# State-space sequence mixers with gated normalisation and feed-forward refinement

A Trainium2 kernel in Tile, and a series of changes to it. Each change is traced through the code, then its result is given.

Each `mixer` call walks groups of `GC` = 2 chunks of 128 tokens, and `front` prepares the next group while `chunk` works on the current one. TensorE forms projections, decay sums and products in 2 KiB PSUM banks, ScalarE applies the table functions, and VectorE and GpSimd do the elementwise work. The squares needed for the output normalisation are collected in two `sq` tiles per chunk, and `tail` projects and normalises that chunk while the next one has already begun. Small steps wait in the lists `small` and `later_on` and are issued between the larger ones. The order between engines comes from the reads and writes of each tile, and each tag's `bufs` count limits how many of its tiles are live.

## The inputs

The reference program's inputs, by name, type and shape:

~~~text
L0_attn_a_x: float32 [4, 1024, 512]
L0_attn_a_in_proj_w: float32 [2192, 512]
L0_attn_a_conv_w: float32 [1152, 4]
L0_attn_a_conv_b: float32 [1152]
L0_attn_a_dt_bias: float32 [16]
L0_attn_a_A_log: float32 [16]
L0_attn_a_D: float32 [16]
L0_attn_a_norm_w: float32 [1024]
L0_attn_a_out_proj_w: float32 [512, 1024]
L0_attn_b_in_proj_w: float32 [512, 2368]
L0_attn_b_conv_w: float32 [1280, 4]
L0_attn_b_conv_b: float32 [1280]
L0_attn_b_A_log: float32 [64]
L0_attn_b_D: float32 [64]
L0_attn_b_dt_bias: float32 [64]
L0_attn_b_norm_w: float32 [1024]
L0_attn_b_out_proj_w: float32 [1024, 512]
L0_ffn_in_gamma: float32 [512]
L0_ffn_in_beta: float32 [512]
L0_ffn_agg_w: float32 [512, 512]
L0_ffn_agg_b: float32 [512]
L0_ffn_pn_gamma: float32 [512]
L0_ffn_pn_beta: float32 [512]
L0_ffn_d1_w: float32 [512, 2048]
L0_ffn_d1_b: float32 [2048]
L0_ffn_d2_w: float32 [2048, 512]
L0_ffn_d2_b: float32 [512]
L0_ffn_bc_w: float32 [512, 512]
L0_ffn_bc_b: float32 [512]
L0_ffn_gate_w: float32 [512, 512]
L0_ffn_gate_b: float32 [512]
L0_ffn_out_gamma: float32 [512]
L0_ffn_out_beta: float32 [512]
~~~

## The kernel

This version passes the check below. Parts that the changes do not touch are left out, as marked.

~~~python
from contextlib import ExitStack
import concourse.bass as bass
import concourse.tile as tile
from concourse import mybir
from concourse.masks import make_identity
from concourse._compat import with_exitstack
F32 = mybir.dt.float32
BF16 = mybir.dt.bfloat16
F16 = mybir.dt.float16
AF = mybir.ActivationFunctionType
ALU = mybir.AluOpType
PSUM = bass.MemoryType.PSUM
P = 128
GC = 2
GT = GC * P
D = 512
KD = D // P
E = 1024
KE = E // P
FF = 2048
KF = FF // P
TAPS = 4
HIST = TAPS - 1
A_MIN = -200.0
A_SCALE = 2.0**-40
A_LOG_MAX = 88.0
A_ROUND = 1.5 * 2.0**15
LO_SCALE = 2.0**10
LOG_TERMS = [0.24393907, 0.21398561, 0.28620207, 0.3999871, 0.6666668, 2.0]
MASKED = -(2.0**15)
class Mixer:
    def __init__(self, name, heads, state, c_at, mup_z, mup_conv, eps, norm_after_gate):
        self.name = name
        self.heads = heads
# ... lines 35 to 48 left out
MIX_A = Mixer("a", 16, 64, (KE, 64), 1.0, 1.0, 1e-6, True)
MIX_B = Mixer("b", 64, 128, (KE + 1, 0), 0.25, 0.5, 1e-5, False)
# ... lines 51 to 88 left out
):
    nc = tc.nc
    NB, S, _ = x.shape
    NCH = S // P
    NT = NB * NCH
    const = ctx.enter_context(tc.tile_pool(name="const", bufs=1))
    xp = ctx.enter_context(tc.tile_pool(name="xp", bufs=6, reuse_waits="tile"))
    dr = ctx.enter_context(tc.tile_pool(name="dr", bufs=1, space=bass.MemoryType.DRAM))
    wts = ctx.enter_context(tc.tile_pool(name="wts", bufs=1))
    pp = ctx.enter_context(tc.tile_pool(name="pp", bufs=2, reuse_waits="tile"))
# ... lines 99 to 101 left out
    for part in ("a", "b"):
        streams.append([dr.tile([P, D], F32, tag=f"x{part}{i}", name=f"x{part}{i}") for i in range(NT)])
    streams.append([out_rows[i] for i in range(NT)])
    def load_x(src, i, name):
        t = xp.tile([P, D], F32, tag="x", name=name)
        nc.sync.dma_start(t, src[i])
        return t
    def load_big(tag, shape, src, name, parts):
        t = wts.tile(shape, F32, tag=tag, name=name)
        v = src.rearrange("(k p) n -> p k n", p=P)
        for i, (k0, k1, n0, n1) in enumerate(parts):
            eng = nc.sync if i % 2 == 0 else nc.gpsimd
            eng.dma_start(t[:, k0:k1, n0:n1], v[:, k0:k1, n0:n1])
        return t
    first_x = [load_x(x_rows, i, f"x_first{i}") for i in range(GC)]
    ident = const.tile([P, P], F32, tag="ident", name="ident")
    make_identity(nc, ident)
    ones = const.tile([P, P], F32, tag="ones", name="ones")
    nc.vector.memset(ones, 1.0)
    le = const.tile([P, P], F32, tag="le", name="le")
# ... lines 122 to 124 left out
    gt = const.tile([P, P], F32, tag="gt", name="gt")
# ... lines 126 to 128 left out
    later = const.tile([P, P], BF16, tag="later", name="later")
    nc.vector.tensor_scalar(later, le, 1.0, -MASKED, ALU.subtract, ALU.mult)
    ident16 = const.tile([P, P], BF16, tag="ident16", name="ident16")
    nc.vector.tensor_copy(ident16, ident)
    neg_half = const.tile([P, 1], F32, tag="neg_half", name="neg_half")
    nc.vector.memset(neg_half, -0.5)
    def rsqrt(v):
        nc.gpsimd.tensor_tensor(v, v, neg_half[: v.shape[0]], ALU.pow)
    def layer_stats(pool, src, eps, tag, name, out=None):
        n = src.shape[0]
        st = pool.tile([P, 6], F32, tag=f"st_{tag}", name=f"st_{name}")
        nc.vector.bn_stats(st[:n], src)
        mv = pool.tile([P, 2], F32, tag=f"mv_{tag}", name=f"mv_{name}") if out is None else out
        nc.vector.bn_aggr(mv[:n], st[:n])
        nc.vector.tensor_scalar_add(mv[:n, 1:2], mv[:n, 1:2], eps)
        rsqrt(mv[:n, 1:2])
        return mv[:n]
    def normalize(dst, src, mv):
        nc.vector.tensor_scalar(dst, src, mv[:, 0:1], mv[:, 1:2], ALU.subtract, ALU.mult)
    def mixer(m, in_w, conv_w, conv_b, dt_bias, A_log, Dv, norm_w, out_w, src, dst, first, stats, last_step=None):
        NH, HD, N = m.heads, m.head, m.state
        HB = 4
        HT = P // HD
        HALF = NH // 2
        CT = max(HD, 32)
        CG = P // CT
        HC = CT // HD
        HW = 2 * HC - 1
        TS = NH // 16
        HP = max(NH, 32)
        LB = 4
        SH = P // N
        SW = E // SH
        NE = 2 * NH + NH // SH
        def state_at(half):
            return (slice(half * N, half * N + N), slice(0, 512)) if SH == 2 else (slice(0, N), slice(half * 512, half * 512 + 512))
        stack = ExitStack()
        with stack:
            wk = stack.enter_context(tc.tile_pool(name=f"wk_{m.name}", bufs=1, reuse_waits="tile"))
            sm = stack.enter_context(tc.tile_pool(name=f"sm_{m.name}", bufs=2, reuse_waits="tile"))
            p_mm = stack.enter_context(tc.tile_pool(name=f"mm_{m.name}", bufs=7, space=PSUM))
            p_y = stack.enter_context(tc.tile_pool(name=f"y_{m.name}", bufs=1, space=PSUM))
            dram = stack.enter_context(tc.tile_pool(name=f"cs_{m.name}", bufs=2, space=bass.MemoryType.DRAM))
            def mm(name):
                return p_mm.tile([P, 512], F32, tag="mm", name=name)
            cuts = [(m.z0, 256), (m.bc0, m.cols), (m.h0, m.h0 + 512), (m.h0 + 512, m.bc0), (256, m.h0)]
            w_in = load_big(
                "w1", [P, KD, m.cols], in_w, f"w_in_{m.name}", [(0, KD, n0, n1) for n0, n1 in cuts]
            )
            cw = wk.tile([P, m.tiles, TAPS], F32, tag="cw", name=f"cw_{m.name}")
            nc.sync.dma_start(cw, conv_w)
            cb = wk.tile([P, m.tiles], F32, tag="cb", name=f"cb_{m.name}")
            nc.sync.dma_start(cb, conv_b)
            nw = wk.tile([P, KE], F32, tag="nw", name=f"nw_{m.name}")
            nc.sync.dma_start(nw, norm_w)
            dtb = wk.tile([P, NH], F32, tag="dtb", name=f"dtb_{m.name}")
            nc.sync.dma_start(dtb, dt_bias.partition_broadcast(P))
            Ab = wk.tile([P, NH], F32, tag="Ab", name=f"Ab_{m.name}")
            nc.sync.dma_start(Ab, A_log.partition_broadcast(P))
            Dc = wk.tile([P, KE], F32, tag="Dc", name=f"Dc_{m.name}")
            d_heads = Dv.rearrange("(e h) -> h e", h=HT)
            for h in range(HT):
                nc.sync.dma_start(
                    Dc[h * HD : (h + 1) * HD, :], d_heads[h : h + 1, :].to_broadcast([HD, KE])
                )
            w_out = load_big("w2", [P, KE, D], out_w, f"w_out_{m.name}", [(0, KE, 0, D)])
            nc.vector.tensor_scalar_mul(cw, cw, 0.5 * m.mup_conv)
            nc.vector.tensor_scalar_mul(cb, cb, 0.5)
            nc.vector.tensor_scalar_min(Ab, Ab, A_LOG_MAX)
            nc.scalar.activation(Ab, Ab, AF.Exp)
            nc.vector.tensor_scalar_mul(Ab, Ab, -A_SCALE)
            for e in range(KE):
                nc.vector.tensor_scalar_mul(w_out[:, e, :], w_out[:, e, :], nw[:, e : e + 1])
            hdts = [
                wk.tile([P, NH // HC, HW, HD], F32, tag=f"hdt{i}", name=f"hdt_{m.name}_{i}") for i in range(2)
            ]
            if HC > 1:
                for t in hdts:
                    nc.gpsimd.memset(t, 0.0)
            eye = ident.rearrange("p (r w) -> p r w", w=32)
            flags = wk.tile([P, 2 * HB + 3], F32, tag="flags", name=f"flags_{m.name}")
            for i, at in enumerate(
                [slice(2 + h + 10 * lo, 7 + h + 10 * lo, 4) for lo in (0, 1) for h in range(HB)]
                + [slice(10 * lo, 10 * lo + 2) for lo in (0, 1)]
                + [slice(20, 21)]
            ):
                nc.vector.tensor_reduce(flags[:, i : i + 1], eye[:, :, at], mybir.AxisListType.XY, ALU.add)
            heads4, first2, row20 = flags[:, :HB], flags[:, 2 * HB : 2 * HB + 1], flags[:, 2 * HB + 2 :]
            nc.vector.scalar_tensor_tensor(
                heads4, flags[:, HB : 2 * HB], 1.0 / LO_SCALE, heads4, ALU.mult, ALU.add
            )
            nc.vector.scalar_tensor_tensor(
                first2, flags[:, 2 * HB + 1 : 2 * HB + 2], 1.0 / LO_SCALE, first2, ALU.mult, ALU.add
            )
            pasts, sums = [], []
            for i in range(2):
                past = wk.tile([P, TS, P], F16, tag=f"past{i}", name=f"past_{m.name}_{i}")
                nc.vector.tensor_scalar_mul(
                    past.rearrange("p t s -> p (t s)"), first2.to_broadcast([P, TS * P]), -1.0
                )
                nc.vector.tensor_scalar(past[:, :, 64:], past[:, :, 64:], row20, None, ALU.add)
                upto = wk.tile([P, TS, HB, P], F16, tag=f"upto{i}", name=f"upto_{m.name}_{i}")
                for t in range(TS):
                    nc.vector.tensor_copy(upto[:, t], heads4.unsqueeze(2).to_broadcast([P, HB, P]))
                    nc.vector.scalar_tensor_tensor(
                        upto[:, t, :, :64],
                        row20.unsqueeze(1).to_broadcast([P, HB, 64]),
                        MASKED,
                        upto[:, t, :, :64],
                        ALU.mult,
                        ALU.add,
                    )
                pasts.append(past)
                sums.append(upto)
            sign = wk.tile([P, 1], F32, tag="sign", name=f"sign_{m.name}")
            nc.vector.memset(sign, -1.0)
# ... lines 245 to 247 left out
            def catch_up():
                while later_on:
                    later_on.pop(0)()
            small = []
            def large(*args, **kw):
                nc.tensor.matmul(*args, **kw)
                if small:
                    small.pop(0)()
            def finish(part):
                while any(p is part for p, _ in pending):
                    small.pop(0)()
            pending = []
            def defer(part, steps, first=False):
                runs = []
                for n, step in enumerate(steps):
                    last = n == len(steps) - 1
                    if last:
                        pending.append((part, None))
                    def run(step=step, last=last):
                        step()
                        if last:
                            pending[:] = [p for p in pending if p[0] is not part]
                    runs.append(run)
                small[:] = runs + small if first else small + runs
            class Group:
                def __init__(self, b, g):
                    self.b, self.g = b, g
                    self.tag = f"{m.name}_{b}_{g}"
                    self.xs = []
                    self.early = {}
                    for c in range(GC):
                        i = b * NCH + g * GC + c
                        self.xs.append(first[i] if i < len(first) else load_x(src, i, f"x_{self.tag}_{c}"))
                    tiles = [b * NCH + g * GC + c for c in range(GC)]
                    self.steps = [] if last_step is None else [last_step(i, x) for i, x in zip(tiles, self.xs)]
            def norm(f, prev):
                tag = f.tag
                mv = sm.tile([P, GC, 3], F32, tag="mv_x", name=f"mv_{tag}")
                def measure(c):
                    st = sm.tile([P, 6], F32, tag="st_x", name=f"st_{tag}_{c}")
                    nc.vector.bn_stats(st, f.xs[c])
                    nc.vector.bn_aggr(mv[:, c, 0:2], st)
                    nc.vector.tensor_scalar_add(mv[:, c, 1:2], mv[:, c, 1:2], 1e-5)
                    rsqrt(mv[:, c, 1:2])
# ... lines 292 to 305 left out
                for c in range(GC):
                    nc.vector.scalar_tensor_tensor(mv[:, c, 2:3], mv[:, c, 0:1], -1.0, mv[:, c, 1:2], ALU.mult, ALU.mult)
                    xn = wk.tile([P, D], F32, tag="xn", name=f"xn_{tag}_{c}", bufs=2)
# ... lines 309 to 314 left out
                xnT = f.xnT = wk.tile([P, KD, HIST + GT], F32, tag="xnT", name=f"xnT_{tag}", bufs=3)
# ... lines 316 to 319 left out
                def turn(c, k, tps={}):
                    if k == 0:
                        tps[c] = mm(f"tpx_{tag}_{c}")
                    nc.tensor.transpose(tps[c][:, k * P : (k + 1) * P], xns[c][:, k * P : (k + 1) * P], ident)
                    if k == KD - 1:
                        nc.scalar.copy(
                            xnT[:, :, HIST + c * P : HIST + (c + 1) * P], tps[c].rearrange("p (k t) -> p k t", k=KD)
                        )
                defer(xnT, [lambda c=c, k=k: turn(c, k) for c in range(GC) for k in range(KD)])
                yield
            def front(f, behind):
# ... lines 331 to 333 left out
                f.Bc = wk.tile([N, GT], F32, tag="Bc", name=f"Bc_{tag}", bufs=2)
                f.Cc = wk.tile([P, GT], F32, tag="Cc", name=f"Cc_{tag}", bufs=2)
                f.hs = []
                us = {}
                def convolve(j):
# ... lines 339 to 347 left out
                    u = us[j] = wk.tile([P, GT], F32, tag="u", name=f"u_{tag}_{j}", bufs=3)
# ... lines 349 to 355 left out
                def silu(j):
                    u = us.pop(j)
                    th = wk.tile([P, GT], F32, tag="th", name=f"th_{tag}_{j}", bufs=2)
# ... lines 359 to 369 left out
                    if j % 2 == 0:
                        f.hs.append(wk.tile([P, 2, GT], F32, tag="h", name=f"h_{tag}_{j}", bufs=8))
                    nc.vector.scalar_tensor_tensor(f.hs[-1][:, j % 2, :], th, 1.0, u, ALU.add, ALU.mult)
                v = sm.tile([P, GC, NH], F32, tag="v", name=f"v_{tag}", bufs=1)
                pds = []
                def project_dt(c, k):
                    if k == 0:
                        pds.append(mm(f"pd_{tag}_{c}"))
                    nc.tensor.matmul(
                        pds[c][:, :NH],
                        xnT[:, k, HIST + c * P : HIST + (c + 1) * P],
                        w_in[:, k, m.dt0 : m.dt0 + NH],
                        start=(k == 0),
                        stop=(k == KD - 1),
                    )
                    if k == KD - 1:
                        nc.vector.tensor_add(v[:, c, :], pds[c][:, :NH], dtb)
# ... lines 387 to 389 left out
                def gate(n):
# ... lines 391 to 403 left out
                    if q == 1:
                        tz = wk.tile([P, 512], F32, tag="t2k", name=f"tz_{tag}_{rr}", bufs=4)
                        nc.scalar.activation(tz, pz, AF.Tanh, scale=gc)
                        later_on.append(lambda: gated(pz, tz))
                def gated(pz, tz):
                    z = wk.tile([P, 2, GT], F32, tag="z", name=f"z_{tag}_{len(f.zs)}", bufs=7)
                    nc.vector.scalar_tensor_tensor(z.rearrange("p e t -> p (e t)"), tz, 1.0, pz, ALU.add, ALU.mult)
                    f.zs.append(z)
                def softplus():
                    finish(v)
                    dt = f.dt = sm.tile([P, GC, NH], F32, tag="dt", name=f"dt_{tag}")
# ... lines 415 to 417 left out
                    exu = wk.tile([P, 512], F32, tag="t2k", name=f"exu_{tag}", bufs=4)
# ... lines 419 to 434 left out
                    a = f.a = sm.tile([P, GC, NH], F32, tag="a", name=f"a_{tag}")
                    nc.vector.tensor_mul(a, dt, Ab.unsqueeze(1).to_broadcast([P, GC, NH]))
                    nc.vector.tensor_scalar(a, a, A_MIN * A_SCALE, 1.0 / A_SCALE, ALU.max, ALU.mult)
                    parts = wk.tile([P, 512], F32, tag="t2k", name=f"parts_{tag}", bufs=4)
# ... lines 439 to 456 left out
                    ncs = wk.tile([P, 512], F32, tag="t2k", name=f"ncs_{tag}", bufs=4)
                    two = wk.tile([P, 2, GT], F16, tag="two", name=f"two_{tag}")
# ... lines 459 to 461 left out
                    f.cs = dram.tile([GC, 2 * HP // 4, 2, 4, P], F16, tag="cs", name=f"csd_{tag}")
# ... lines 463 to 489 left out
            def heads_of(ap):
                return ap.rearrange("p (h d) -> p h d", d=HD)
            def over_head(ap, parts, n):
                return ap.unsqueeze(2).to_broadcast([parts, n, HD])
            def packed(t, n):
                return t[:, n, 0::2, :]
            def lay_sums(f, c):
                k = f.b * NCH + f.g * GC + c
                past, upto = pasts[k % 2], sums[k % 2]
                upto = upto.rearrange("(r w) t h l -> r w t h l", w=32)
                for i in range(2):
                    rows = f.cs[c, i * HP // 4 : (i * HP + NH) // 4].rearrange("(t r) j h l -> t r j h l", r=4)
                    for j in range(2):
                        nc.sync.dma_start(upto[:, 10 * i + j], rows[:, :, j].rearrange("t r h l -> r t h l"))
                    for r in range(4):
                        p0 = 32 * r + 10 * i + 2
                        nc.sync.dma_start(past[p0 : p0 + 2 * HB], rows[:, r].rearrange("t j h l -> (j h) t l"))
            state = {"S": None, "tail": iter(())}
            def tail(f, c, sqs):
                i = f.b * NCH + f.g * GC + c
                tag = f"{m.name}_{i}"
                cols = slice(c * P, (c + 1) * P)
                pout = mm(f"pout_{tag}")
                ssq = mm(f"ssq_{tag}")
                for e in range(KE):
                    on = dict(start=(e == 0), stop=(e == KE - 1))
                    nc.tensor.matmul(pout, f.hs[e // 2][:, e % 2, cols], w_out[:, e, :], **on)
                    if e >= KE - 2:
                        nc.tensor.matmul(
                            ssq[:, 0:1], sqs[0][:, e - KE + 2, :], ones[:, 0:1], start=(e == KE - 2), stop=(e == KE - 1)
                        )
                po = wk.tile([P, D], F32, tag="t2k", name=f"out_{tag}", bufs=4)
                rs = sm.tile([P, 1], F32, tag="rs", name=f"rs_{tag}", bufs=1)
                def leave():
                    nc.scalar.copy(po, pout)
                    nc.vector.tensor_scalar(rs, ssq[:, 0:1], 1.0 / E, m.eps, ALU.mult, ALU.add)
                    rsqrt(rs)
                later_on.append(leave)
                yield
                nc.vector.tensor_scalar_mul(rs, rs, gc)
                nc.vector.scalar_tensor_tensor(f.xs[c], po, rs, f.xs[c], ALU.mult, ALU.add)
                later_on.append(lambda: nc.scalar.dma_start(dst[i], f.xs[c]))
                layer_stats(sm, f.xs[c], 1e-5, "g", f"g{tag}", out=stats[:, i, 0:2])
                later_on.append(
                    lambda: nc.vector.scalar_tensor_tensor(
                        stats[:, i, 2:3], stats[:, i, 0:1], -1.0, stats[:, i, 1:2], ALU.mult, ALU.mult
                    )
                )
                yield
            def prologue(f, c):
# ... lines 540 to 561 left out
                def skip(half):
                    for e in range(4 * half, 4 * half + 4):
                        h = f.hs[e // 2][:, e % 2, cols]
                        nc.scalar.activation(h, h, AF.Identity, scale=Dc[:, e : e + 1])
                def sums_of(q):
# ... lines 567 to 585 left out
                    else:
                        nc.tensor.transpose(misc[:, P + NE : P + NE + N], f.Bc[:, cols], ident[:N, :N])
                        Gm = wk.tile([P, P], F32, tag="Gm", name=f"Gm_{tag}", bufs=2)
                        nc.vector.tensor_mul(Gm, misc[:, :P], le)
                        ea = sm.tile([P, NE], F32, tag="ea", name=f"ea_{tag}", bufs=2)
                        nc.scalar.activation(ea, misc[:, P : P + NE], AF.Exp)
                        Bt = wk.tile([P, N], F32, tag="Bt", name=f"Bt_{tag}", bufs=2)
# ... lines 593 to 597 left out
            def chunk(f, c, following):
                ci = f.g * GC + c
                i = f.b * NCH + ci
                tag = f"{m.name}_{i}"
                cols = slice(c * P, (c + 1) * P)
                begin, end = ci == 0, ci == NCH - 1
                hs, zs, a, Bc, Cc = f.hs, f.zs, f.a, f.Bc, f.Cc
                past, upto = pasts[i % 2], sums[i % 2]
                last = state["tail"]
                hdt = hdts[i % 2]
                finish(f)
                Gm, ea, Bt = f.early[c]
                el, er, et = ea[:, :NH], ea[:, NH : 2 * NH], ea[:, 2 * NH :]
                if c + 1 < GC:
                    defer(f, prologue(f, c + 1))
                def decays(t):
                    sg = [mm(f"seg_{tag}_{t}_{r}").rearrange("p (h l) -> p h l", h=HB) for r in range(4)]
                    for r in range(4):
                        for q in range(2):
                            at = slice(64 * q, 64 * q + 64)
                            nc.tensor.matmul(
                                sg[r][at, :, at],
                                ident16[at, at],
                                later[at, at].unsqueeze(1).to_broadcast([64, HB, 64]),
                                start=True,
                                stop=False,
                                skip_group_check=True,
                            )
                    for r in range(4):
                        rows = slice(32 * r, 32 * r + 21)
                        nc.tensor.matmul(
                            sg[r], past[rows, t, :], upto[rows, t], start=False, stop=True, skip_group_check=True
                        )
                    Ls = []
                    for r0 in (0, 2):
                        L = wk.tile([P, 2, HB, P], F32, tag="L", name=f"L_{tag}_{t}_{r0}", bufs=LB)
                        for r in range(2):
                            nc.scalar.activation(L[:, r], sg[r0 + r], AF.Exp)
                        Ls.append(L)
                    return Ls
                def weigh(Ls):
                    for L in Ls:
                        Lr = L.rearrange("p r h l -> p (r h) l")
                        nc.vector.tensor_mul(Lr, Lr, Gm.unsqueeze(1).to_broadcast([P, 2 * HB, P]))
                def inner(t, Ls, half, py, started):
                    for n in range(2 * HB):
                        if CG == 4:
                            u, cg = divmod(n, CG)
# ... lines 646 to 660 left out
                def from_state():
# ... lines 662 to 667 left out
                    for half, po in enumerate(pos):
                        tmp = wk.tile([P, 512], F32, tag="yo", name=f"yo_{tag}_{half}", bufs=2)
# ... lines 670 to 673 left out
                def open_y(half):
                    py = p_y.tile([P, 4, P], F32, tag="y", name=f"py_{tag}_{half}")
                    if not begin:
                        for q in range(4):
                            nc.tensor.matmul(
                                py[:, q, :],
                                tmps[half][:, q * P : (q + 1) * P],
                                ident,
                                start=(q == 0),
                                stop=False,
                                is_transpose=True,
                                skip_group_check=True,
                            )
                    return py, [not begin] * CG
                sqs = []
                def close_y(half, py):
                    sq = wk.tile([P, 4, P], F32, tag="sq", name=f"sq_{tag}_{half}", bufs=2)
                    for r in range(2):
# ... lines 692 to 694 left out
                        if not m.norm_after_gate:
                            nc.scalar.activation(sr, yh, AF.Square)
                        nc.gpsimd.tensor_mul(yh, yh, zs[half * 2 + r][:, :, cols])
                        if m.norm_after_gate:
                            later_on.append(
                                lambda sr=sr, yh=yh: nc.scalar.activation(sr, yh, AF.Square, scale=gc)
                            )
                    sqs.append(sq)
                def to_state():
# ... lines 704 to 706 left out
                    for q in range(2 // SH):
                        pst = mm(f"pst_{tag}_{q}")
                        for half in range(q, q + SH):
                            rows, hsl = state_at(half)
                            nc.tensor.matmul(
                                pst[rows],
                                Bt,
                                hdr[:, half * 512 : half * 512 + 512],
                                start=True,
                                stop=True,
                                skip_group_check=True,
                            )
                        if begin:
                            nc.vector.tensor_copy(Sp[:, hsl], pst)
                        else:
                            nc.vector.tensor_add(Sp[:, hsl], Sp[:, hsl], pst)
                    state["S"] = Sp
                state.pop("fold", lambda: None)()
                L0 = decays(0)
                next(last, None)
                if not begin:
                    from_state()
                if not end:
                    hdr = wk.tile([P, E], F32, tag="hdr", name=f"hdr_{tag}")
                    nc.gpsimd.tensor_mul(
                        hdr.rearrange("p (n u d) -> p n u d", u=HC, d=HD),
                        packed(hdt, slice(0, NH // HC)),
                        er.rearrange("p (n u) -> p n u", u=HC).unsqueeze(3).to_broadcast([P, NH // HC, HC, HD]),
                    )
                    if begin:
                        Sp = wk.tile([P, SW], F32, tag="S", name=f"S_{tag}")
                    else:
                        Sp = state["S"]
                        nc.gpsimd.tensor_mul(heads_of(Sp), heads_of(Sp), over_head(et, P, NH // SH))
                yield 2.0
                weigh(L0)
                if CG == 4:
# ... lines 744 to 762 left out
                    for half in range(2):
                        inner(2, L2, half, py, on)
                    yield 2.2
                    for half in range(2):
                        inner(3, L3, half, py, on)
                    close_y(1, py)
                else:
                    next(last, None)
                    yield 2.5
                    to_state()
                    yield 2.0
                    for half in range(2):
                        py, on = open_y(half)
                        inner(0, L0, half, py, on)
                        close_y(half, py)
                        yield 3.8
                if following is not None:
                    lay_sums(*following)
                def fold():
                    nc.vector.tensor_add(sqs[0], sqs[0], sqs[1])
                    nc.vector.tensor_add(sqs[0][:, :2], sqs[0][:, :2], sqs[0][:, 2:])
                state["fold"] = fold
                state["tail"] = tail(f, c, sqs)
                yield 2.4
            groups = [(b, g) for b in range(NB) for g in range(NCH // GC)]
            with tc.manual_schedule(
                engines={
# ... lines 790 to 794 left out
            ):
# ... lines 796 to 801 left out
                for n in range(len(groups)):
                    if n + 2 < len(groups):
                        fs.append(Group(*groups[n + 2]))
                    f, ahead, behind = (fs + [None, None])[n : n + 3]
                    pieces = front(ahead, behind) if ahead is not None else iter(())
                    due = 0.0
                    for c in range(GC):
                        following = (f, c + 1) if c + 1 < GC else (None if ahead is None else (ahead, 0))
                        for us in chunk(f, c, following):
                            due += us
# ... lines 812 to 819 left out
                            catch_up()
                    for _ in pieces:
                        catch_up()
                state.pop("fold")()
                for _ in state["tail"]:
                    catch_up()
    def ffn(r, src, dst, stats):
        CG = P // 32
        KQ = KF // CG
        stack = ExitStack()
        with stack:
            wk = stack.enter_context(tc.tile_pool(name=f"wk_f{r}", bufs=1, reuse_waits="tile"))
            sm = stack.enter_context(tc.tile_pool(name=f"sm_f{r}", bufs=4, reuse_waits="tile"))
            sgs = [dr.tile([P, D], F32, tag=f"sg{i}", name=f"sgd_{r}_{i}") for i in range(NT)] if dst is None else None
            p_tp = stack.enter_context(tc.tile_pool(name=f"tp_f{r}", bufs=2, space=PSUM))
            p_g = stack.enter_context(tc.tile_pool(name=f"g_f{r}", bufs=2, space=PSUM))
            p_t = stack.enter_context(tc.tile_pool(name=f"t_f{r}", bufs=2, space=PSUM))
            p_c = stack.enter_context(tc.tile_pool(name=f"c_f{r}", bufs=2, space=PSUM))
            def row(src, tag, parts=P, pool=wk):
                t = pool.tile([parts, D], F32, tag=tag, name=f"{tag}_{r}", bufs=1)
                nc.gpsimd.dma_start(t, src.partition_broadcast(parts))
                return t
            def col(src, tag, n):
                t = wk.tile([P, n], F32, tag=tag, name=f"{tag}_{r}")
                nc.sync.dma_start(t, src)
                return t
            d2_rows = d2_w.rearrange("(s r) n -> s r n", s=2)
            w_d2b = wk.tile([P, KF // 2, D], F32, tag="d2b_w", name=f"d2b_w_{r}")
            w_agg = wk.tile([P, KD, D], F32, tag="aggbc", name=f"agg_{r}")
            gw = wk.tile([P, KD, D], F32, tag="gw", name=f"gw_{r}")
            nc.gpsimd.dma_start(gw, gate_w.rearrange("(k p) n -> p k n", p=P))
            gb = row(gate_b, "gb")
            ing, inb = col(in_gamma, "ing", KD), col(in_beta, "inb", KD)
            agb, d2b = row(agg_b, "agb", NB), row(d2_b, "d2b", NB)
            png, pnb = col(pn_gamma, "png", KD), col(pn_beta, "pnb", KD)
            d1b = col(d1_b, "d1b", KF)
            nc.sync.dma_start(w_agg, agg_w.rearrange("(k p) n -> p k n", p=P))
            w_d1 = load_big("w1", [P, KD, FF], d1_w, f"d1_{r}", [(0, KD, q * D, (q + 1) * D) for q in range(FF // D)])
            w_d2 = [load_big("w2", [P, KF // 2, D], d2_rows[0], f"d2a_{r}", [(0, KE, 0, D)])]
            nc.gpsimd.dma_start(w_d2b, d2_rows[1].rearrange("(k p) n -> p k n", p=P))
            w_d2.append(w_d2b)
            gam, bet, bcb = row(out_gamma, "gam", pool=pp), row(out_beta, "bet", pool=pp), row(bc_b, "bcb", NB)
            def spread(ap):
                return ap.unsqueeze(2).to_broadcast([P, ap.shape[1], NB])
            def zero_columns(tag, n):
                t = wk.tile([P, n, 32], F32, tag=tag, name=f"{tag}_{r}")
                nc.gpsimd.memset(t, 0.0)
                return t
            tnT = zero_columns("tnT", KD)
            hT = zero_columns("hT", KF)
            sums = wk.tile([P, NB], F32, tag="sums", name=f"sums_{r}")
            nc.vector.tensor_copy(sums, ident[:, 0:NB])
            for g in range(1, CG):
                nc.vector.tensor_add(sums, sums, ident[:, 32 * g : 32 * g + NB])
            def to_columns(src, n, name):
                tp = p_c.tile([P, 512], F32, tag="c", name=name)
                for k in range(n):
                    nc.tensor.transpose(
                        tp[:, k * NB : (k + 1) * NB], src[:, k * P : (k + 1) * P], ident[:NB, :NB]
                    )
                return tp[:, : n * NB].rearrange("p (k b) -> p k b", k=n)
            def bank(name):
                return p_t.tile([P, D], F32, tag="t", name=name)
            def split_project(src, weight, name):
                ps = bank(name)
                n = len(weight)
                for k in range(n // CG):
                    for g in range(CG):
                        kk = g * (n // CG) + k
                        nc.tensor.matmul(
                            ps[32 * g : 32 * (g + 1), :],
                            src[:, kk, :],
                            weight[kk],
                            start=(k == 0),
                            stop=(k == n // CG - 1),
                        )
                rows = wk.tile([P, D], F32, tag="rows", name=f"rows_{name}", bufs=2)
                nc.scalar.copy(rows, ps)
                ps = bank(f"sum_{name}")
                nc.tensor.matmul(ps[:NB], sums, rows, start=True, stop=True)
                return ps[:NB]
            xl = wk.tile([NB, D], F32, tag="row", name=f"xl_{r}")
            for b in range(NB):
                nc.sync.dma_start(xl[b : b + 1, :], src[b * NCH + NCH - 1][P - 1 : P, :])
            for n, eps in enumerate((1e-5, 1e-6)):
                normalize(xl, xl, layer_stats(sm, xl, eps, "l", f"l{n}_{r}"))
            tx = tnT[:, :, :NB]
            nc.vector.tensor_mul(tx, to_columns(xl, KD, f"tpl_{r}"), spread(ing))
            nc.vector.tensor_add(tx, tx, spread(inb))
            th = wk.tile([NB, D], F32, tag="thought", name=f"thought_{r}")
            nc.vector.tensor_add(
                th, split_project(tnT, [w_agg[:, k, :] for k in range(KD)], f"agg_ps_{r}"), agb
            )
            for s in range(4):
                tag = f"{r}_{s}"
                tn = wk.tile([NB, D], F32, tag="row", name=f"tn_{tag}")
                normalize(tn, th, layer_stats(sm, th, 1e-6, "l", f"t{tag}"))
                nc.vector.tensor_mul(tx, to_columns(tn, KD, f"tpt_{tag}"), spread(png))
                nc.vector.tensor_add(tx, tx, spread(pnb))
                ps = bank(f"d1_ps_{tag}")
                for k in range(KD):
# ... lines 921 to 928 left out
                hr = wk.tile([P, D], F32, tag="rows", name=f"hr_{tag}", bufs=2)
                nc.scalar.copy(hr, ps)
                tp = p_c.tile([P, 512], F32, tag="c", name=f"tph_{tag}")
# ... lines 932 to 943 left out
            def gate(i):
                tag = f"{r}_{i}"
                xi = load_x(src, i, f"x_f{tag}")
                xn = wk.tile([P, D], F32, tag="xn", name=f"xn_f{tag}", bufs=3)
                nc.scalar.activation(xn, xi, AF.Identity, bias=stats[:, i, 2:3], scale=stats[:, i, 1:2])
                tp = p_tp.tile([P, 512], F32, tag="tp", name=f"tpg_{tag}")
                for k in range(KD):
                    nc.tensor.transpose(tp[:, k * P : (k + 1) * P], xn[:, k * P : (k + 1) * P], ident)
                xnT = wk.tile([P, KD, P], F32, tag="xnT", name=f"xnT_f{tag}", bufs=2)
                nc.scalar.copy(xnT.rearrange("p k t -> p (k t)"), tp)
                ps = p_g.tile([P, 512], F32, tag="g", name=f"g_ps_{tag}")
                for k in range(KD):
                    nc.tensor.matmul(ps, xnT[:, k, :], gw[:, k, :], start=(k == 0), stop=(k == KD - 1))
                sg = wk.tile([P, D], F32, tag="sg", name=f"sg_{tag}", bufs=NT if sgs is None else 3)
# ... lines 958 to 965 left out
            w_bc = wk.tile([P, KD, D], F32, tag="aggbc", name=f"bc_{r}")
            nc.sync.dma_start(w_bc, bc_w.rearrange("(k p) n -> p k n", p=P))
            nc.vector.tensor_scalar_mul(bcb, bcb, 0.5)
            thT = wk.tile([P, KD, NB], F32, tag="thT", name=f"thT_{r}")
# ... lines 970 to 973 left out
            hb = wk.tile([NB, D], F32, tag="row", name=f"hb_{r}")
            nc.vector.scalar_tensor_tensor(hb, ps[:NB], 0.5, bcb, ALU.mult, ALU.add)
            hbd = dr.tile([NB, D], F32, tag="hb", name=f"hbd_{r}")
            nc.sync.dma_start(hbd, hb)
            hbc = {}
            def last_step(i, xi):
# ... lines 980 to 982 left out
                if b not in hbc:
                    hbc[b] = pp.tile([P, D], F32, tag="hbc", name=f"hbc_{r}_{b}")
                    nc.sync.dma_start(hbc[b], hbd[b].partition_broadcast(P))
                if sgs is not None:
                    sg = pp.tile([P, D], F32, tag="sgl", name=f"sgl_{tag}")
                    nc.sync.dma_start(sg, sgs[i])
                def steps():
                    nc.vector.scalar_tensor_tensor(sg, sg, 1.0, hbc[b], ALU.add, ALU.mult)
                    if dst is None:
                        o = pp.tile([P, D], F32, tag="o", name=f"o_{tag}", bufs=1)
                    else:
                        o = wk.tile([P, D], F32, tag="xn", name=f"o_{tag}", bufs=3)
# ... lines 995 to 1014 left out
    stats = [pp.tile([P, NT, 3], F32, tag="stats", name=f"stats_{r}") for r in range(2)]
# ... lines 1016 to 1019 left out
def _columns(v):
    return v.reshape(-1, P).T
def _taps(w):
    return w.reshape(-1, P, TAPS).transpose(1, 0, 2)
_A, _B, _F = "L0_attn_a_", "L0_attn_b_", "L0_ffn_"
_INS = [
# ... lines 1026 to 1059 left out
def kernel(**inputs):
# ... lines 1061 to 1065 left out
    for name, lay in _INS:
# ... lines 1067 to 1069 left out
        args.append(nc.dram_tensor(f"in_{name}", a.shape, mybir.dt.from_np(a.dtype), kind="ExternalInput").ap())
    shape = inputs[_A + "x"].shape
    args.append(nc.dram_tensor("out_0", shape, F32, kind="ExternalOutput").ap())
# ... lines 1073 to 1077 left out
~~~

## The check

Each version is built for the chip and then run in the instruction-level simulator with its race detector on. The run must end, and the outputs must be finite and agree with the reference within bounds. A version can fail by a data race (a PSUM bank conflict among them), a semaphore race, a deadlock, NaN or inf, wrong values, a read of memory that it has not written, or a refusal by the build. The simulator fills memory that was never written with NaN and refuses most reads of bytes that still belong to an earlier tile. Tile gives a tile its slot at its first write; tiles of one tag take their slots in the order in which the code first writes them, while other ready work may be reordered; a deadlock over slots is found when the kernel is built.

## Change 1, to the kernel above

~~~diff
--- before.py
+++ after.py
@@ -514,10 +514,7 @@
                 for e in range(KE):
                     on = dict(start=(e == 0), stop=(e == KE - 1))
                     nc.tensor.matmul(pout, f.hs[e // 2][:, e % 2, cols], w_out[:, e, :], **on)
-                    if e >= KE - 2:
-                        nc.tensor.matmul(
-                            ssq[:, 0:1], sqs[0][:, e - KE + 2, :], ones[:, 0:1], start=(e == KE - 2), stop=(e == KE - 1)
-                        )
+                    nc.tensor.matmul(ssq[:, 0:1], sqs[e // 4][:, e % 4, :], ones[:, 0:1], **on)
                 po = wk.tile([P, D], F32, tag="t2k", name=f"out_{tag}", bufs=4)
                 rs = sm.tile([P, 1], F32, tag="rs", name=f"rs_{tag}", bufs=1)
                 def leave():
@@ -721,7 +718,6 @@
                         else:
                             nc.vector.tensor_add(Sp[:, hsl], Sp[:, hsl], pst)
                     state["S"] = Sp
-                state.pop("fold", lambda: None)()
                 L0 = decays(0)
                 next(last, None)
                 if not begin:
@@ -778,10 +774,6 @@
                         yield 3.8
                 if following is not None:
                     lay_sums(*following)
-                def fold():
-                    nc.vector.tensor_add(sqs[0], sqs[0], sqs[1])
-                    nc.vector.tensor_add(sqs[0][:, :2], sqs[0][:, :2], sqs[0][:, 2:])
-                state["fold"] = fold
                 state["tail"] = tail(f, c, sqs)
                 yield 2.4
             groups = [(b, g) for b in range(NB) for g in range(NCH // GC)]
@@ -820,7 +812,6 @@
                             catch_up()
                     for _ in pieces:
                         catch_up()
-                state.pop("fold")()
                 for _ in state["tail"]:
                     catch_up()
     def ffn(r, src, dst, stats):
~~~

The change removes `fold` and its two pops, and makes `tail` accumulate `ssq` with eight matmuls over all columns of `sqs[0]` and `sqs[1]` instead of two matmuls over the folded `sqs[0]`. Two things are to be checked: whether both `sq` tiles keep their slots until `tail` has read them, and whether every square, including those queued in `later_on`, is written before the `ssq` matmuls read it.

`close_y` opens `sq` with `tag="sq"` and `bufs=2` once per half, so one chunk fills both slots. The next write to the tag is the next chunk's `close_y`. Ahead of it, right after `L0 = decays(0)`, `next(last, None)` runs `tail` to its first `yield`, and all eight `ssq` matmuls stand before that `yield`. They read only `sqs` and `ones`, both written earlier. Each slot is therefore released by readers issued before its next writer.

With `m.norm_after_gate` the Square goes into `later_on`; otherwise `close_y` issues it directly. A chunk ends at `yield 2.4`, and the loop's `catch_up()` empties the list before the next chunk, or the closing `for _ in state["tail"]`, advances the tail.

For `e` from 0 to 7, `sqs[e // 4][:, e % 4, :]` visits the 2 × 4 blocks once each, the same blocks that `fold` added together. `pout` and `ssq` are separate 2 KiB `mm` tiles, so neither `start` clears the other's bank. `ssq` sums all 1024 squares that `1.0 / E` expects.

Verdict: it passes the check.

Result: the version passed the check.

## Change 2, to the kernel above

~~~diff
--- before.py
+++ after.py
@@ -681,7 +681,6 @@
                                 ident,
                                 start=(q == 0),
                                 stop=False,
-                                is_transpose=True,
                                 skip_group_check=True,
                             )
                     return py, [not begin] * CG
~~~

The change drops `is_transpose=True` from the four matmuls in `open_y`, so `tmps[half]` reaches `py` through ordinary matmuls against `ident`. Two things are to be checked: whether `start=(q == 0)` makes each of the four column blocks of `py` overwrite old data and the matmuls of `inner` add to it, and whether `tmps[half]` is written and finite in all the elements that the product sums over.

`py` is `[P, 4, P]` in F32: 512 words, 2 KiB, exactly one bank. Each of the four matmuls writes 128 partitions, hence all four quadrants. The Trainium skill, page "PSUM — Partial Sum Buffer", says that a starting matmul clears the written-bits of the whole bank in the quadrants it touches, and that a matmul without the flag overwrites where a bit is clear and adds where it is set. So `q` = 0 clears 512 columns and fills the first 128; `q` = 1, 2 and 3 find their 128 columns clear and overwrite them. All bits are then set, as `[not begin] * CG` tells `inner`, whose products add.

`tmp` is `[P, 512]`, and the slices `q * P : (q + 1) * P` cover it. As stationary operand it enters transposed, and each output is one element times 1.0 plus 127 elements times 0.0, so all 128 partitions must be finite. The transposes of the kernel above read these same elements and place every one in `py`, and that kernel is given as passing. The product is the transpose.

Verdict: it passes the check.

Result: the version passed the check.

## Change 3, on top of change 1

~~~diff
--- before.py
+++ after.py
@@ -175,16 +175,17 @@
             w_in = load_big(
                 "w1", [P, KD, m.cols], in_w, f"w_in_{m.name}", [(0, KD, n0, n1) for n0, n1 in cuts]
             )
+            q = nc.scalar if first else nc.sync
+            Ab = wk.tile([P, NH], F32, tag="Ab", name=f"Ab_{m.name}")
+            q.dma_start(Ab, A_log.partition_broadcast(P))
             cw = wk.tile([P, m.tiles, TAPS], F32, tag="cw", name=f"cw_{m.name}")
-            nc.sync.dma_start(cw, conv_w)
+            q.dma_start(cw, conv_w)
             cb = wk.tile([P, m.tiles], F32, tag="cb", name=f"cb_{m.name}")
-            nc.sync.dma_start(cb, conv_b)
+            q.dma_start(cb, conv_b)
+            dtb = wk.tile([P, NH], F32, tag="dtb", name=f"dtb_{m.name}")
+            q.dma_start(dtb, dt_bias.partition_broadcast(P))
             nw = wk.tile([P, KE], F32, tag="nw", name=f"nw_{m.name}")
             nc.sync.dma_start(nw, norm_w)
-            dtb = wk.tile([P, NH], F32, tag="dtb", name=f"dtb_{m.name}")
-            nc.sync.dma_start(dtb, dt_bias.partition_broadcast(P))
-            Ab = wk.tile([P, NH], F32, tag="Ab", name=f"Ab_{m.name}")
-            nc.sync.dma_start(Ab, A_log.partition_broadcast(P))
             Dc = wk.tile([P, KE], F32, tag="Dc", name=f"Dc_{m.name}")
             d_heads = Dv.rearrange("(e h) -> h e", h=HT)
             for h in range(HT):
@@ -678,7 +679,6 @@
                                 ident,
                                 start=(q == 0),
                                 stop=False,
-                                is_transpose=True,
                                 skip_group_check=True,
                             )
                     return py, [not begin] * CG
~~~

The change moves the loads of `Ab` and `dtb` ahead of `nw`, issues them and those of `cw` and `cb` on `nc.scalar` when `first` is non-empty, and drops `is_transpose=True` in `open_y`. Two things are to be checked: whether the first readers of those four tiles wait for their loads on either queue, and whether the ordinary matmuls against `ident` leave `py` holding the transposed `tmps[half]` for `inner` to accumulate onto.

`Ab`, `cw`, `cb` and `dtb` each have their own tag in `wk`, a pool opened for this mixer call, and the load is the first write of each. Their first readers are `tensor_scalar_mul` on `cw` and `cb`, `tensor_scalar_min` on `Ab`, and `tensor_add` with `dtb` in `project_dt`. All stand later in the code, so each gets a wait on its load's semaphore. The Trainium skill, page "DMA: Bandwidth & Descriptors", says the full count of 16 means that the data has landed, whichever queue issued it. On `nc.scalar` the loads precede `activation(Ab, Ab, AF.Exp)`, which needs the `min`, which needs the `Ab` load ahead of it; no circle forms.

In `open_y` the stationary `tmps[half]` times `ident` gives its transpose, each element times 1.0 plus zeros. `py` is one 2 KiB bank. `start` at `q` = 0 clears all its bits on 128 partitions, the next three matmuls overwrite 128 clear columns each, and `inner` then adds onto 512 set columns.

Verdict: it passes the check.

Result: the version passed the check.

## Change 4, on top of change 1

~~~diff
--- before.py
+++ after.py
@@ -206,38 +206,37 @@
                 for t in hdts:
                     nc.gpsimd.memset(t, 0.0)
             eye = ident.rearrange("p (r w) -> p r w", w=32)
-            flags = wk.tile([P, 2 * HB + 3], F32, tag="flags", name=f"flags_{m.name}")
+            flags = wk.tile([P, 2 * HB + 5], F32, tag="flags", name=f"flags_{m.name}")
             for i, at in enumerate(
                 [slice(2 + h + 10 * lo, 7 + h + 10 * lo, 4) for lo in (0, 1) for h in range(HB)]
                 + [slice(10 * lo, 10 * lo + 2) for lo in (0, 1)]
-                + [slice(20, 21)]
+                + [slice(20 + n, 21 + n) for n in range(3)]
             ):
                 nc.vector.tensor_reduce(flags[:, i : i + 1], eye[:, :, at], mybir.AxisListType.XY, ALU.add)
-            heads4, first2, row20 = flags[:, :HB], flags[:, 2 * HB : 2 * HB + 1], flags[:, 2 * HB + 2 :]
+            heads4, first2 = flags[:, :HB], flags[:, 2 * HB : 2 * HB + 1]
             nc.vector.scalar_tensor_tensor(
                 heads4, flags[:, HB : 2 * HB], 1.0 / LO_SCALE, heads4, ALU.mult, ALU.add
             )
             nc.vector.scalar_tensor_tensor(
                 first2, flags[:, 2 * HB + 1 : 2 * HB + 2], 1.0 / LO_SCALE, first2, ALU.mult, ALU.add
             )
+            steps = [(slice(0, 64), slice(64, P)), (slice(0, 32), slice(32, 64)), (slice(64, 96), slice(96, P))]
+            steps = [(flags[:, 2 * HB + 2 + n : 2 * HB + 3 + n], *at) for n, at in enumerate(steps)]
             pasts, sums = [], []
             for i in range(2):
                 past = wk.tile([P, TS, P], F16, tag=f"past{i}", name=f"past_{m.name}_{i}")
                 nc.vector.tensor_scalar_mul(
                     past.rearrange("p t s -> p (t s)"), first2.to_broadcast([P, TS * P]), -1.0
                 )
-                nc.vector.tensor_scalar(past[:, :, 64:], past[:, :, 64:], row20, None, ALU.add)
+                for on, _, s in steps:
+                    nc.vector.tensor_scalar(past[:, :, s], past[:, :, s], on, None, ALU.add)
                 upto = wk.tile([P, TS, HB, P], F16, tag=f"upto{i}", name=f"upto_{m.name}_{i}")
                 for t in range(TS):
                     nc.vector.tensor_copy(upto[:, t], heads4.unsqueeze(2).to_broadcast([P, HB, P]))
-                    nc.vector.scalar_tensor_tensor(
-                        upto[:, t, :, :64],
-                        row20.unsqueeze(1).to_broadcast([P, HB, 64]),
-                        MASKED,
-                        upto[:, t, :, :64],
-                        ALU.mult,
-                        ALU.add,
-                    )
+                    for on, l, _ in steps:
+                        to = upto[:, t, :, l]
+                        spread = on.unsqueeze(1).to_broadcast([P, HB, l.stop - l.start])
+                        nc.vector.scalar_tensor_tensor(to, spread, MASKED, to, ALU.mult, ALU.add)
                 pasts.append(past)
                 sums.append(upto)
             sign = wk.tile([P, 1], F32, tag="sign", name=f"sign_{m.name}")
@@ -610,18 +609,18 @@
                 def decays(t):
                     sg = [mm(f"seg_{tag}_{t}_{r}").rearrange("p (h l) -> p h l", h=HB) for r in range(4)]
                     for r in range(4):
-                        for q in range(2):
-                            at = slice(64 * q, 64 * q + 64)
+                        for q in range(4):
+                            at = slice(32 * q, 32 * q + 32)
                             nc.tensor.matmul(
                                 sg[r][at, :, at],
                                 ident16[at, at],
-                                later[at, at].unsqueeze(1).to_broadcast([64, HB, 64]),
+                                later[at, at].unsqueeze(1).to_broadcast([32, HB, 32]),
                                 start=True,
                                 stop=False,
                                 skip_group_check=True,
                             )
                     for r in range(4):
-                        rows = slice(32 * r, 32 * r + 21)
+                        rows = slice(32 * r, 32 * r + 23)
                         nc.tensor.matmul(
                             sg[r], past[rows, t, :], upto[rows, t], start=False, stop=True, skip_group_check=True
                         )
@@ -678,7 +677,6 @@
                                 ident,
                                 start=(q == 0),
                                 stop=False,
-                                is_transpose=True,
                                 skip_group_check=True,
                             )
                     return py, [not begin] * CG
~~~

The change masks `decays` with 32-wide diagonal blocks and three flag rows instead of 64-wide blocks and one row, and drops `is_transpose=True` in `open_y`. Two things are to be checked: whether the blocks of `later` and rows 20 to 22 of `past` and `upto` together mask exactly the required entries, and whether the `start=True` matmuls leave each `sg[r]` bank ready for the `past`/`upto` matmul.

`later` is 0 where `le` is 1 and −32768 where it is 0; the four blocks `later[at, at]` mask inside the diagonal. Among four 32-wide blocks, six (s, l) pairs have s after l. Row 20 puts 1 in `past` for s from 64 and `MASKED` in `upto` for l below 64, which covers four pairs. Row 21 covers s 32–63 with l 0–31, and row 22 covers s 96–127 with l 64–95. No pair is met twice. `flags` has 8 + 2 + 3 = 13 columns, all reduced, and `slice(32 * r, 32 * r + 23)` includes row 22. `lay_sums` writes rows 0–19 of each 32, so the three rows survive.

Each `start=True` matmul writes 32 partitions, one quadrant. It clears the bits of the whole bank there and sets only the columns `at` of the four heads. Different `q` use different quadrants, so no block undoes another. The `start=False` matmul over 512 columns then adds on the diagonal and overwrites elsewhere.

In `open_y` the product with `ident` is the transpose; only `q` = 0 clears, and the other three blocks overwrite clear columns.

Verdict: it passes the check.

Result: the version passed the check.

## Change 5, on top of change 3

~~~diff
--- before.py
+++ after.py
@@ -515,7 +515,10 @@
                 for e in range(KE):
                     on = dict(start=(e == 0), stop=(e == KE - 1))
                     nc.tensor.matmul(pout, f.hs[e // 2][:, e % 2, cols], w_out[:, e, :], **on)
-                    nc.tensor.matmul(ssq[:, 0:1], sqs[e // 4][:, e % 4, :], ones[:, 0:1], **on)
+                    if e >= KE - 2:
+                        nc.tensor.matmul(
+                            ssq[:, 0:1], sqs[0][:, e - KE + 2, :], ones[:, 0:1], start=(e == KE - 2), stop=(e == KE - 1)
+                        )
                 po = wk.tile([P, D], F32, tag="t2k", name=f"out_{tag}", bufs=4)
                 rs = sm.tile([P, 1], F32, tag="rs", name=f"rs_{tag}", bufs=1)
                 def leave():
@@ -774,6 +777,10 @@
                         yield 3.8
                 if following is not None:
                     lay_sums(*following)
+                def fold():
+                    nc.vector.tensor_add(sqs[0], sqs[0], sqs[1])
+                    nc.vector.tensor_add(sqs[0][:, :2], sqs[0][:, :2], sqs[0][:, 2:])
+                state["fold"] = fold
                 state["tail"] = tail(f, c, sqs)
                 yield 2.4
             groups = [(b, g) for b in range(NB) for g in range(NCH // GC)]
@@ -812,6 +819,7 @@
                             catch_up()
                     for _ in pieces:
                         catch_up()
+                state.pop("fold")()
                 for _ in state["tail"]:
                     catch_up()
     def ffn(r, src, dst, stats):
@@ -834,18 +842,24 @@
                 t = wk.tile([P, n], F32, tag=tag, name=f"{tag}_{r}")
                 nc.sync.dma_start(t, src)
                 return t
+            v_d1 = d1_w.rearrange("(k p) n -> p k n", p=P)
+            w_d1 = wts.tile([P, KD, FF], F32, tag="w1", name=f"d1_{r}")
+            for n0 in range(0, FF, FF // 2):
+                nc.sync.dma_start(w_d1[:, :, n0 : n0 + FF // 2], v_d1[:, :, n0 : n0 + FF // 2])
+            gw = wk.tile([P, KD, D], F32, tag="gw", name=f"gw_{r}")
+            nc.gpsimd.dma_start(gw, gate_w.rearrange("(k p) n -> p k n", p=P))
+            xl = wk.tile([NB, D], F32, tag="row", name=f"xl_{r}")
+            for b in range(NB):
+                nc.sync.dma_start(xl[b : b + 1, :], src[b * NCH + NCH - 1][P - 1 : P, :])
+            w_agg = wk.tile([P, KD, D], F32, tag="aggbc", name=f"agg_{r}")
+            nc.sync.dma_start(w_agg, agg_w.rearrange("(k p) n -> p k n", p=P))
+            gb = row(gate_b, "gb")
+            agb, d2b = row(agg_b, "agb", NB), row(d2_b, "d2b", NB)
+            ing, inb = col(in_gamma, "ing", KD), col(in_beta, "inb", KD)
+            png, pnb = col(pn_gamma, "png", KD), col(pn_beta, "pnb", KD)
+            d1b = col(d1_b, "d1b", KF)
             d2_rows = d2_w.rearrange("(s r) n -> s r n", s=2)
             w_d2b = wk.tile([P, KF // 2, D], F32, tag="d2b_w", name=f"d2b_w_{r}")
-            w_agg = wk.tile([P, KD, D], F32, tag="aggbc", name=f"agg_{r}")
-            gw = wk.tile([P, KD, D], F32, tag="gw", name=f"gw_{r}")
-            nc.gpsimd.dma_start(gw, gate_w.rearrange("(k p) n -> p k n", p=P))
-            gb = row(gate_b, "gb")
-            ing, inb = col(in_gamma, "ing", KD), col(in_beta, "inb", KD)
-            agb, d2b = row(agg_b, "agb", NB), row(d2_b, "d2b", NB)
-            png, pnb = col(pn_gamma, "png", KD), col(pn_beta, "pnb", KD)
-            d1b = col(d1_b, "d1b", KF)
-            nc.sync.dma_start(w_agg, agg_w.rearrange("(k p) n -> p k n", p=P))
-            w_d1 = load_big("w1", [P, KD, FF], d1_w, f"d1_{r}", [(0, KD, q * D, (q + 1) * D) for q in range(FF // D)])
             w_d2 = [load_big("w2", [P, KF // 2, D], d2_rows[0], f"d2a_{r}", [(0, KE, 0, D)])]
             nc.gpsimd.dma_start(w_d2b, d2_rows[1].rearrange("(k p) n -> p k n", p=P))
             w_d2.append(w_d2b)
@@ -889,9 +903,6 @@
                 ps = bank(f"sum_{name}")
                 nc.tensor.matmul(ps[:NB], sums, rows, start=True, stop=True)
                 return ps[:NB]
-            xl = wk.tile([NB, D], F32, tag="row", name=f"xl_{r}")
-            for b in range(NB):
-                nc.sync.dma_start(xl[b : b + 1, :], src[b * NCH + NCH - 1][P - 1 : P, :])
             for n, eps in enumerate((1e-5, 1e-6)):
                 normalize(xl, xl, layer_stats(sm, xl, eps, "l", f"l{n}_{r}"))
             tx = tnT[:, :, :NB]
~~~

The change has `tail` form `ssq` from two blocks of `sqs[0]`, stores `fold` in `state`, pops it after the group loop, and reorders the opening loads of `ffn`. Two things are to be checked: whether each chunk's `fold` runs before its `tail` reads `sqs[0]`, and whether the reordered `w_d1`, `xl` and `w_agg` loads get their slots without waiting on work queued behind them.

`chunk` ends with `state["fold"] = fold` and `state["tail"] = tail(f, c, sqs)`. The following chunk takes `last = state["tail"]`, issues `decays(0)` and calls `next(last, None)`. That runs the `ssq` matmuls at `e` = 6 and 7, which read `sqs[0][:, 0, :]` and `sqs[0][:, 1, :]`. Between these points no line calls the stored function. The following chunk then replaces it with its own, and `state.pop("fold")()` stands only after the group loop. One fold per mixer call is executed, that of the last chunk; the other `NT` − 1 tails read blocks to which nothing was added.

In those chunks `ssq` sums 2 × 128 = 256 squares while `1.0 / E` divides by 1024. With eight equal blocks the mean is a quarter of its value and `rs` comes out twice too large before it scales `po` into `f.xs[c]`.

The loads in `ffn` are sound: `w1` was last read by earlier mixer matmuls, `xl` and `w_agg` are the first tiles of `row` and `aggbc` in a new pool, and none waits on a later load. The output is finite but wrongly scaled.

Verdict: it gives wrong values.

Result: the version gave wrong values.

~~~text
output 0 (4, 1024, 512): relative error 5.560e-01 (under 2e-2 is asked for); farthest at (0, 528, 126): -34.79585266113281 for -5.634124755859375
~~~

## Change 6, on top of change 1

~~~diff
--- before.py
+++ after.py
@@ -678,7 +678,6 @@
                                 ident,
                                 start=(q == 0),
                                 stop=False,
-                                is_transpose=True,
                                 skip_group_check=True,
                             )
                     return py, [not begin] * CG
@@ -834,18 +833,24 @@
                 t = wk.tile([P, n], F32, tag=tag, name=f"{tag}_{r}")
                 nc.sync.dma_start(t, src)
                 return t
+            v_d1 = d1_w.rearrange("(k p) n -> p k n", p=P)
+            w_d1 = wts.tile([P, KD, FF], F32, tag="w1", name=f"d1_{r}")
+            for n0 in range(0, FF, FF // 2):
+                nc.sync.dma_start(w_d1[:, :, n0 : n0 + FF // 2], v_d1[:, :, n0 : n0 + FF // 2])
+            gw = wk.tile([P, KD, D], F32, tag="gw", name=f"gw_{r}")
+            nc.gpsimd.dma_start(gw, gate_w.rearrange("(k p) n -> p k n", p=P))
+            xl = wk.tile([NB, D], F32, tag="row", name=f"xl_{r}")
+            for b in range(NB):
+                nc.sync.dma_start(xl[b : b + 1, :], src[b * NCH + NCH - 1][P - 1 : P, :])
+            w_agg = wk.tile([P, KD, D], F32, tag="aggbc", name=f"agg_{r}")
+            nc.sync.dma_start(w_agg, agg_w.rearrange("(k p) n -> p k n", p=P))
+            gb = row(gate_b, "gb")
+            agb, d2b = row(agg_b, "agb", NB), row(d2_b, "d2b", NB)
+            ing, inb = col(in_gamma, "ing", KD), col(in_beta, "inb", KD)
+            png, pnb = col(pn_gamma, "png", KD), col(pn_beta, "pnb", KD)
+            d1b = col(d1_b, "d1b", KF)
             d2_rows = d2_w.rearrange("(s r) n -> s r n", s=2)
             w_d2b = wk.tile([P, KF // 2, D], F32, tag="d2b_w", name=f"d2b_w_{r}")
-            w_agg = wk.tile([P, KD, D], F32, tag="aggbc", name=f"agg_{r}")
-            gw = wk.tile([P, KD, D], F32, tag="gw", name=f"gw_{r}")
-            nc.gpsimd.dma_start(gw, gate_w.rearrange("(k p) n -> p k n", p=P))
-            gb = row(gate_b, "gb")
-            ing, inb = col(in_gamma, "ing", KD), col(in_beta, "inb", KD)
-            agb, d2b = row(agg_b, "agb", NB), row(d2_b, "d2b", NB)
-            png, pnb = col(pn_gamma, "png", KD), col(pn_beta, "pnb", KD)
-            d1b = col(d1_b, "d1b", KF)
-            nc.sync.dma_start(w_agg, agg_w.rearrange("(k p) n -> p k n", p=P))
-            w_d1 = load_big("w1", [P, KD, FF], d1_w, f"d1_{r}", [(0, KD, q * D, (q + 1) * D) for q in range(FF // D)])
             w_d2 = [load_big("w2", [P, KF // 2, D], d2_rows[0], f"d2a_{r}", [(0, KE, 0, D)])]
             nc.gpsimd.dma_start(w_d2b, d2_rows[1].rearrange("(k p) n -> p k n", p=P))
             w_d2.append(w_d2b)
~~~

The change drops `is_transpose=True` in `open_y` and reorders the opening loads of `ffn`, with `w_d1` first in two `nc.sync` halves and an `xl` tile loaded there in addition to the later one. Two things are to be checked: whether the two `xl` tiles can follow each other in the `row` slot, and whether the loads queued behind `w_d1` on `nc.sync` can all proceed.

Tag `row` in `wk` has one slot. The first `xl` is written by `NB` DMAs on `nc.sync` and has no reader, because the name is bound again before `layer_stats` uses it. Its release needs only those DMAs. The second `xl` is written by `NB` DMAs further back on the same queue, which wait for that release and load the same rows. `normalize` and `layer_stats` read this second tile, so the slot passes on with every reader behind the right writer.

`w_d1` needs the single `w1` slot, last held by `w_in`. Its readers are projection matmuls of the preceding mixer, issued before `ffn`, and none needs a load of `ffn`. Two halves of 1024 columns fill `FF` = 2048. Behind it, `xl` needs rows stored earlier through `nc.scalar`; `w_agg` and the columns are first tiles of their tags; `w_d2` needs `w_out`, whose readers also precede. The queue drains in turn.

In `open_y`, `q` = 0 clears the one bank of `py`, the other three products with `ident` overwrite clear columns, and `inner` adds to the transpose.

Verdict: it passes the check.

Result: the version passed the check.
